# A change to a kernel

A Trainium2 kernel in raw Bass. Each change is traced through the code before it is run; then its result is given, and at the end why.

## The inputs

From the reference program:

~~~python
kernel_name = 'mk_flamingo_gated_d1_seqx_r4_667d55'
~~~

The reference program's inputs, by name, type and shape:

~~~text
x: float32 [8, 112, 256]
ctx_1024: float32 [8, 375, 256]
g_xattn: float32 [1]
g_ffn: float32 [1]
L0_xattn_Wq: float32 [256, 256]
L0_xattn_bq: float32 [256]
L0_xattn_Wk: float32 [256, 256]
L0_xattn_bk: float32 [256]
L0_xattn_Wv: float32 [256, 256]
L0_xattn_bv: float32 [256]
L0_xattn_Wo: float32 [256, 256]
L0_xattn_bo: float32 [256]
L0_ffn_gate_w: float32 [256, 8]
L0_ffn_gate_b: float32 [8]
L0_ffn_sw1: float32 [1, 256, 512]
L0_ffn_sb1: float32 [1, 512]
L0_ffn_sw2: float32 [1, 256, 256]
L0_ffn_sb2: float32 [1, 256]
L0_ffn_rw1: float32 [8, 256, 512]
L0_ffn_rb1: float32 [8, 512]
L0_ffn_rw2: float32 [8, 256, 256]
L0_ffn_rb2: float32 [8, 256]
~~~

## The kernel

This version passes the check below. Parts that the changes do not touch are left out, as marked.

~~~python
from contextlib import ExitStack
import concourse.bass as bass
from concourse import mybir
BF16 = mybir.dt.bfloat16
I32 = mybir.dt.int32
U32 = mybir.dt.uint32
F32 = mybir.dt.float32
F32R = mybir.dt.float32r
ALU = mybir.AluOpType
ACT = mybir.ActivationFunctionType
AX = mybir.AxisListType
B, S, D = 8, 112, 256
HEADS, HD = 16, 16
KC = D // 128
TOK = B * S
HALF = TOK // 2
G = 4
NG = HEADS // G
E = 9
ER = 8
F = 256
PIECES = 3
PW = 512
EPS = 1e-5
NEG = -1e30
LEAST = -3e38
PART = 128
TOP = 2
NT = TOP * TOK // PART + ER - 1
XG = 4
NV = 4
def block_kernel(nc, x, ctxT, wqT, wkT, wvT, woT, bqk, bvo, gates, gate_w, gate_b, w_all, b_routed,
                 b1_shared, b2_shared, out):
    with ExitStack() as ctx:
        def sb(name, shape, dt=F32, scope=ctx):
            return scope.enter_context(nc.sbuf_tensor(name, shape, dt))
        def sem(name):
            return ctx.enter_context(nc.semaphore(name))
        x_sb = sb("x_sb", [S, B, D])
        w_hi = sb("w_hi", [128, E * PIECES * PW], F32R)
        w_lo = sb("w_lo", [128, E * PIECES * PW], F32R)
        ident = sb("ident", [128, 128])
        ones_r = sb("ones_r", [128, 128], F32R)
        gate_cols = sb("gate_cols", [128, 2])
        tanh_gate = sb("tanh_gate", [128, 2])
        stats = sb("stats", [S, B, 6])
        meanvar = sb("meanvar", [S, B, 2])
        std = sb("std", [S, B])
        rstd = sb("rstd", [S, B])
        att = ctx.enter_context(ExitStack())
        ctxT_sb = sb("ctxT_sb", [128, KC, TOK], scope=att)
        xhatT = sb("xhatT", [128, KC, TOK], scope=att)
        wq_sb = sb("wq_sb", [128, KC, D], scope=att)
        wk_sb = sb("wk_sb", [128, KC, D], scope=att)
        wv_sb = sb("wv_sb", [128, KC, D], scope=att)
        wo_sb = sb("wo_sb", [128, KC, D], scope=att)
        bqk_sb = sb("bqk_sb", [128, 2, KC], scope=att)
        bvo_sb = sb("bvo_sb", [S, 2, D], scope=att)
        qT = sb("qT", [128, KC, TOK], scope=att)
        kT = sb("kT", [128, KC, TOK], scope=att)
        v_sb = sb("v_sb", [S, B, D], scope=att)
        mask = sb("mask", [S, S], scope=att)
        q_now = sb("q_now", [128, KC, S], scope=att)
        k_diag = sb("k_diag", [128, NG, G, 2, S], scope=att)
        v_pad = sb("v_pad", [S, HEADS // 2, 2, 2, HD], scope=att)
        raw = sb("raw", [128, PIECES, PW], scope=att)
        sc_sb = sb("sc_sb", [S, 2, G, S], scope=att)
        rowmax = sb("rowmax", [S, 2, G], scope=att)
        pT_sb = sb("pT_sb", [S, 2, G, S], scope=att)
        sums = sb("sums", [S, HEADS], scope=att)
        rsum = sb("rsum", [S, HEADS], scope=att)
        rexp = sb("rexp", [S, HEADS, HD], scope=att)
        rT_sb = sb("rT_sb", [128, KC, S], scope=att)
        oT_sb = sb("oT_sb", [128, KC, S], scope=att)
        y_sb = sb("y_sb", [S, D], scope=att)
        early = att.enter_context(ExitStack())
        xhat = sb("xhat", [S, B, D], scope=early)
        early.close()
        probs = sb("probs", [S, NG, G, S], scope=att)
        att.close()
        x2n_all = sb("x2n", [128, B * D])
        x2n = x2n_all[0:S, :].rearrange("p (b d) -> p b d", b=B)
        gw_sb = sb("gw_sb", [128, KC, ER])
        gb_sb = sb("gb_sb", [S, ER])
        b1s = sb("b1s", [128, 2 * KC])
        b1s_half = sb("b1s_half", [128, KC])
        b2s = sb("b2s", [S, D])
        bias = sb("bias", [128, 2 * F + D], F32R)
        pg = sb("pg", [S, B, ER])
        pg2 = sb("pg2", [S, B, ER])
# ... lines 91 to 93 left out
        first = sb("first", [S, B])
        hot = sb("hot", [S, TOP, B, ER])
        both = sb("both", [S, 2 * B, ER], BF16)
        iota8 = sb("iota8", [S, B, ER])
        before = sb("before", [S, S], BF16)
        ones_b = sb("ones_b", [S, 128], BF16)
        iota_j = sb("iota_j", [128, ER, 7])
# ... lines 101 to 162 left out
        x_rows = nc.dram_tensor("x_rows", [TOK, D], F32, kind="Internal").ap()
        y_rows = nc.dram_tensor("y_rows", [TOP * TOK + NT * PART, D], F32, kind="Internal").ap()
        bank = [ctx.enter_context(nc.psum_tensor(f"bank{n}", [128, 512], F32)) for n in range(8)]
        def grid(t, p, n, w):
            return t[0:p, 0:n * w].rearrange("p (n w) -> p n w", n=n)
# ... lines 168 to 180 left out
        s_wk, s_wv, s_wq, s_small, s_b, s_wo = (
            sem(n) for n in ("wk_in", "wv_in", "wq_in", "small_in", "biases_in", "wo_in"))
# ... lines 183 to 185 left out
        s_const, s_zero = sem("consts_ready"), sem("zeros_ready")
        s_k, s_kt = sem("k_projected"), sem("kT_ready")
        s_v, s_vs = sem("v_projected"), sem("v_ready")
        s_st2 = sem("meanvars_ready")
        s_st, s_stats, s_std, s_rstd, s_xh = (
            sem("stats_ready"), sem("meanvar_ready"), sem("std_ready"), sem("rstd_ready"), sem("xhat_ready"))
        s_xt, s_xts = sem("xhat_transposed"), sem("xhatT_ready")
        s_q, s_qt = sem("q_projected"), sem("qT_ready")
# ... lines 194 to 196 left out
        s_kd = [sem(f"k_diag_in{g}") for g in range(NG)]
        s_sc, s_mk, s_sh, s_ex, s_sum = (
            sem("scores_ready"), sem("scores_masked"), sem("scores_shifted"),
            sem("probs_ready"), sem("sums_ready"))
# ... lines 201 to 229 left out
        s_fin, s_out = sem("out_ready"), sem("out_stored")
        block = ctx.enter_context(nc.Block())
        def head_rows(h):
            return slice(HD * (h % 8), HD * (h % 8) + HD)
        @block.sync
        def _(sp):
            for n in range(2):
                sp.dma_start(x_sb[:, n * B // 2:(n + 1) * B // 2, :], x[:, n * B // 2:(n + 1) * B // 2, :])\
                    .then_inc(s_x[n], 16)
            sp.dma_start(bqk_sb[:, :, :], bqk).then_inc(s_small, 16)
            sp.dma_start(bvo_sb[:, :, :], bvo.partition_broadcast(S)).then_inc(s_small, 16)
            sp.dma_start(gate_cols[:, :], gates.partition_broadcast(128)).then_inc(s_small, 16)
            sp.dma_start(wv_sb[:, :, :], wvT).then_inc(s_wv, 16)
            sp.dma_start(wq_sb[:, :, :], wqT).then_inc(s_wq, 16)
            sp.dma_start(wo_sb[:, :, :], woT).then_inc(s_wo, 16)
            for j in range(PIECES):
                sp.dma_start(raw[:, j, :], w_all[j]).then_inc(s_raw[j], 16)
            def load_keys(p, g):
                for h in range(G * g, G * g + G):
                    sp.dma_start(k_diag[head_rows(h), g, h % G, :, :],
                                 kT[head_rows(h), h // 8, bass.ds(p * (2 * S), 2 * S)]).then_inc(s_kd[g], 16)
            sp.wait_ge(s_zero, 1)
            sp.wait_ge(s_kt, 2 * KC)
            for g in range(NG):
                load_keys(0, g)
            def load_weights(e, j):
                sp.wait_ge(s_wlo, PIECES * (e - 1) + j + 1)
                sp.dma_start(raw[:, j, :], w_all[bass.ds(PIECES * e + j, 1)].rearrange("a p n -> (a p) n"))\
                    .then_inc(s_raw[j], 16)
            with sp.Fori(0, B // 2 - 1) as p:
                for j in range(PIECES):
                    load_weights(2 * p + 1, j)
                for g in range(NG):
                    sp.wait_ge(s_sc, NG * (2 * p + 1) + g + 1)
                    load_keys(p + 1, g)
                    if g:
                        load_weights(2 * p + 2, g - 1)
            for e in (B - 1, B):
                for j in range(PIECES):
                    load_weights(e, j)
            sp.wait_ge(s_x2, B)
            sp.wait_ge(s_wlo, PIECES * E)
            sp.dma_start(gw_sb[:, :, :], gate_w).then_inc(s_gl, 16)
            sp.dma_start(gb_sb[:, :], gate_b.partition_broadcast(S)).then_inc(s_gl, 16)
            sp.dma_start(b_raw[:, :], b_routed).then_inc(s_b, 16)
            sp.dma_start(b1s[:, :], b1_shared).then_inc(s_b, 16)
            sp.dma_start(b2s[:, :], b2_shared.partition_broadcast(S)).then_inc(s_b, 16)
            for n in range(2):
                half = slice(n * B // 2, (n + 1) * B // 2)
                sp.wait_ge(s_xh, B + (n + 1) * B // 2)
                sp.dma_start(x_rows.rearrange("(b s) d -> s b d", s=S)[:, half, :], x2n[:, half, :])\
                    .then_inc(s_xr, 16)
            sp.wait_ge(s_brow, 2)
            sp.wait_ge(s_fc, 1)
            sp.dma_start(bias[0:ER, :].bitcast(F32), b_hi[:, :].bitcast(F32)).then_inc(s_bias, 16)
            sp.dma_start(bias[ER:2 * ER, :].bitcast(F32), b_lo[:, :].bitcast(F32)).then_inc(s_bias, 16)
            for n in range(2):
                sp.wait_ge(s_yw[n], 16 * ((NT + 1 - n) // 2))
            for b in range(B):
                sp.dma_start(y_back[:, :, b, :],
                             y_rows[0:TOP * TOK, :].rearrange("(k b s) d -> s k b d", k=TOP, s=S)[:, :, b, :])\
                    .then_inc(s_yback[b], 16)
            for b in range(B):
# ... lines 293 to 296 left out
        def _(pool):
            nc.gpsimd.memset(ident[:, :], 0.0).then_inc(s_const, 1)
            nc.gpsimd.memset(mask[:, :], 0.0).then_inc(s_const, 1)
            pool.wait_ge(s_const, 2)
            nc.gpsimd.affine_select(out=ident[:, :], in_=ident[:, :], compare_op=ALU.not_equal, fill=1.0,
                                    base=0, pattern=[[-1, 128]], channel_multiplier=1).then_inc(s_const, 1)
            nc.gpsimd.affine_select(out=mask[:, :], in_=mask[:, :], compare_op=ALU.is_ge, fill=NEG,
                                    base=0, pattern=[[-1, S]], channel_multiplier=1).then_inc(s_const, 1)
            nc.gpsimd.memset(k_diag[:, :, :, :, :], 0.0).then_inc(s_zero, 1)
            nc.gpsimd.memset(v_pad[:, :, :, :, :], 0.0).then_inc(s_const, 1)
            nc.gpsimd.memset(ones_r[:, :].bitcast(F32), 1.0).then_inc(s_const, 1)
            def split(e, j):
                    at = bass.ds(PW * (PIECES * e + j), PW)
                    pool.wait_ge(s_whi, PIECES * e + j + 1)
                    nc.gpsimd.tensor_tensor(w_lo[:, at], raw[:, j, :], w_hi[:, at], ALU.subtract)\
                        .then_inc(s_wlo, 1)
            def shift(b, g):
                pool.wait_ge(s_mk, NG * b + g + 1)
                nc.gpsimd.tensor_tensor(sc_sb[:, g % 2, :, :], sc_sb[:, g % 2, :, :],
                                        rowmax[:, g % 2, :].unsqueeze(2).to_broadcast([S, G, S]), ALU.subtract)\
                    .then_inc(s_sh, 1)
            with pool.Fori(0, B) as b:
                for g in range(NG):
                    shift(b, g)
                    if g:
                        split(b, g - 1)
            for j in range(PIECES):
                split(E - 1, j)
            pool.wait_ge(s_wlo, PIECES * E)
            pool.wait_ge(s_x2, B)
            nc.gpsimd.memset(bias[:, :].bitcast(F32), 0.0).then_inc(s_fc, 1)
            small = dict(allow_small_or_imprecise_dtypes=True)
            nc.gpsimd.iota(iota8[:, :, :], pattern=[[0, B], [1, ER]], base=0, channel_multiplier=0, **small)
# ... lines 330 to 333 left out
            nc.gpsimd.iota(row8[:, :], pattern=[[0, 1]], base=0, channel_multiplier=1, **small).then_inc(s_fc, 1)
            nc.gpsimd.iota(dump[:, :], pattern=[[-PART, NT]], base=-TOP * TOK, channel_multiplier=-1, **small)
            nc.gpsimd.iota(vals[:, :, 1], pattern=[[S, TOP * B]], base=0, channel_multiplier=1, **small)
            nc.gpsimd.memset(vals[:, :, 0], 1.0)
# ... lines 338 to 362 left out
            def gather(t):
                if t >= XG:
                    pool.wait_ge(s_xtp, t - XG + 1)
                nc.gpsimd.indirect_dma_start(
                    xg[:, t % XG, :], None, x_rows, bass.IndirectOffsetOnAxis(ap=tok_i[:, t:t + 1], axis=0),
                    bounds_check=TOK - 1).then_inc(s_xg[t % XG], 16)
            def scatter(t):
                pool.wait_ge(s_yo, t + 1)
                nc.gpsimd.indirect_dma_start(
                    y_rows, bass.IndirectOffsetOnAxis(ap=row_i[:, t:t + 1], axis=0), ye[:, t % 2, :], None,
                    bounds_check=TOP * TOK + NT * PART - 1).then_inc(s_yw[t % 2], 16)
            pool.wait_ge(s_idx, 1)
            pool.wait_ge(s_xr, 32)
            pool.wait_ge(s_us, 8)
            for t in range(NT + XG + 1):
                if t < NT:
                    gather(t)
                if t > XG:
                    scatter(t - XG - 1)
        @block.tensor
        def _(pe):
            def project(ps, w, rhs, m, n):
                for k in range(KC):
                    last = nc.tensor.matmul(ps[:, 0:HALF], w[:, k, m * 128:(m + 1) * 128],
                                            rhs[:, k, n * HALF:(n + 1) * HALF], start=(k == 0), stop=(k == KC - 1))
                return last
            pe.wait_ge(s_wk, 16)
            for n in range(2):
                pe.wait_ge(s_ctx[n], 16)
                for m in range(KC):
                    project(bank[2 * n + m], wk_sb, ctxT_sb, m, n).then_inc(s_k, 1)
            def values(p):
                if p >= 2:
                    pe.wait_ge(s_vs, p - 1)
                for b in (2 * p, 2 * p + 1):
                    for k in range(KC):
                        mm = nc.tensor.matmul(bank[6 + p % 2][0:S, (b % 2) * D:(b % 2 + 1) * D],
                                              ctxT_sb[:, k, b * S:(b + 1) * S], wv_sb[:, k, :],
                                              start=(k == 0), stop=(k == KC - 1))
                mm.then_inc(s_v, 1)
            pe.wait_ge(s_wv, 16)
            values(0)
            values(1)
            pe.wait_ge(s_const, 3)
            for n in range(2):
                for b in range(4 * n, 4 * n + 4):
                    pe.wait_ge(s_xh, b + 1)
                    for k in range(KC):
                        t = 2 * n + k
                        if b == 4 * n:
                            pe.wait_ge(s_kt, t + 1)
                        mm = nc.tensor.transpose(bank[t][:, (b % 4) * S:(b % 4 + 1) * S],
                                                 xhat[:, b, k * 128:(k + 1) * 128], ident[0:S, 0:S])
                mm.then_inc(s_xt, 1)
            pe.wait_ge(s_wq, 16)
            for n in range(2):
                pe.wait_ge(s_xts, KC * (n + 1))
                for m in range(KC):
                    if n:
                        pe.wait_ge(s_qt, m + 1)
                    project(bank[4 + m], wq_sb, xhatT, m, n).then_inc(s_q, 1)
            values(2)
            values(3)
            def scores(b, g, first):
                if g % 2 == 0:
                    pe.wait_ge(s_qn[g // 2], b + 1)
                pe.wait_ge(s_kd[g], 16 * G * (b // 2 + 1))
                if not (first and g < 2):
                    pe.wait_ge(s_mk, NG * b + g - 1)
                nc.tensor.matmul(sc_ps[g % 2], q_now[:, g // 2, :],
                                 k_diag[:, g, :, bass.ds(b % 2, 1), :].rearrange("p h o s -> p h (o s)"),
                                 start=True, stop=True).then_inc(s_sc, 1)
            def turn(b, g, first):
                pe.wait_ge(s_ex, NG * b + g + 1)
                if not (first and g < 2):
                    pe.wait_ge(s_pts, NG * b + g - 1)
                for h in range(G):
                    mm = nc.tensor.transpose(pT_ps[g % 2][:, h, :], probs[:, g, h, :], ident[0:S, 0:S])
                mm.then_inc(s_pt, 1)
            def pv(b, g, first):
                pe.wait_ge(s_pts, NG * b + g + 1)
                if g == 0:
                    pe.wait_ge(s_vp, b + 1)
                    if not first:
                        pe.wait_ge(s_on, b)
                for h in range(G):
                    pair = 2 * g + h // 2
                    at = 32 * (pair % 4)
                    mm = nc.tensor.matmul(oT_ps[at:at + 32, g // 2, :],
                                          v_pad[:, pair, h % 2, :, :].rearrange("p a d -> p (a d)"),
                                          pT_sb[:, g % 2, h, :], start=(h % 2 == 0), stop=(h % 2 == 1))
                mm.then_inc(s_pv, 1)
            def turn_rsum(b, first):
                pe.wait_ge(s_re, b + 1)
                if not first:
                    pe.wait_ge(s_rts, b)
                for k in range(KC):
                    mm = nc.tensor.transpose(rT_ps[:, k, :],
                                             rexp[:, 8 * k:8 * k + 8, :].rearrange("p a d -> p (a d)"),
                                             ident[0:S, 0:S])
                mm.then_inc(s_rt, 1)
            def out_proj(b, first):
                pe.wait_ge(s_on, b + 1)
                if first:
                    pe.wait_ge(s_wo, 16)
                    pe.wait_ge(s_vs, B // 2)
                else:
                    pe.wait_ge(s_yb, b)
                for k in range(KC):
                    mm = nc.tensor.matmul(y_ps, oT_sb[:, k, :], wo_sb[:, k, :], start=(k == 0), stop=(k == KC - 1))
                mm.then_inc(s_y, 1)
            def attend(i, now=True, before=True, last=True, first=False, second=False, third=False):
                for g in range(NG):
                    if now:
                        scores(i, g, first)
                    if last and g == 1:
                        out_proj(i - 2, third)
                    if before:
                        turn(i - 1, g, second)
                        if g:
                            pv(i - 1, g - 1, second)
                if before:
                    turn_rsum(i - 1, second)
                    pv(i - 1, NG - 1, second)
            attend(0, before=False, last=False, first=True)
            attend(1, last=False, second=True)
            attend(2, third=True)
            with pe.Fori(3, B) as i:
                attend(i)
            attend(B, now=False)
            out_proj(B - 1, False)
            for n in range(2):
                for b in range(4 * n, 4 * n + 4):
                    pe.wait_ge(s_xh, B + b + 1)
                    for k in range(KC):
                        mm = nc.tensor.transpose(bank[2 * n + k][:, (b % 4) * S:(b % 4 + 1) * S],
                                                 x2n[:, b, k * 128:(k + 1) * 128], ident[0:S, 0:S])
                mm.then_inc(s_x2t, 1)
            pe.wait_ge(s_gl, 32)
            for b in range(B):
                pe.wait_ge(s_x2t32, KC * (b // 4 + 1))
                for k in range(KC):
                    mm = nc.tensor.matmul(lg_ps[:, b, :], x2T[:, k, b * S:(b + 1) * S], gw_sb[:, k, :],
                                          start=(k == 0), stop=(k == KC - 1))
            mm.then_inc(s_lg, 1)
            SHARED = (E - 1) * PIECES * PW
            def shared_up(n):
                for m in range(KC):
                    for half in range(2):
# ... lines 512 to 522 left out
                        mm.then_inc(s_us, 1)
            pe.wait_ge(s_wlo, PIECES * E)
            pe.wait_ge(s_x2lo, 4)
            shared_up(0)
# ... lines 527 to 557 left out
            def split_product(ps, par, sel, parts_hi, parts_lo, col, width, bias_at):
                nc.tensor.matmul(ps, sel[:, par, :].to_broadcast([128, 128]), bias[:, bias_at:bias_at + width],
                                 start=True, stop=False)
                for k in range(KC):
                    rh = w_hi[:, bass.ds(col + k * width, width)]
                    rl = w_lo[:, bass.ds(col + k * width, width)]
                    nc.tensor.matmul(ps, parts_hi[:, par, k, :], rh, start=False, stop=False)
                    nc.tensor.matmul(ps, parts_hi[:, par, k, :], rl, start=False, stop=False)
                    mm = nc.tensor.matmul(ps, parts_lo[:, par, k, :], rh, start=False, stop=(k == KC - 1))
                return mm
            def turn_x(t, n, first):
                par = n % 2
                pe.wait_ge(s_xg[n], (t // XG + 1) * 16)
                if not first:
                    pe.wait_ge(s_xtl, t - 1)
                for k in range(KC):
                    mm = nc.tensor.transpose(xt_ps[par][:, k, :], xg[:, n, k * 128:(k + 1) * 128], ident[:, :])
                mm.then_inc(s_xtp, 1)
            def up(t, par, col, first):
                pe.wait_ge(s_xtl, t + 1)
                if not first:
                    pe.wait_ge(s_gg, t - 1)
                split_product(h_ps[par][:, :], par, sel_up, xT_hi, xT_lo, col, 2 * F, 0).then_inc(s_h, 1)
            def turn_g(t, par, first):
                pe.wait_ge(s_gg, t + 1)
                if not first:
                    pe.wait_ge(s_gtl, t - 1)
                for k in range(2):
                    mm = nc.tensor.transpose(gt_ps[par][:, k, :], gg[:, par, k * 128:(k + 1) * 128], ident[:, :])
                mm.then_inc(s_gt, 1)
            def down(t, par, col, first):
                pe.wait_ge(s_gtl, t + 1)
                if not first:
                    pe.wait_ge(s_yo, t - 1)
                split_product(ye_ps[par][:, 0:D], par, sel_down, gT_hi, gT_lo, col + 2 * PW, D, 2 * F).then_inc(s_ye, 1)
            def column(t):
                e = pe.value_load(tile_ei[0:1, bass.ds(t, 1)], min_val=0, max_val=ER - 1)
                return e * (PIECES * PW)
            def tile_step(t, n, first=False, second=False, third=False, more=True):
                par = n % 2
                if more:
                    turn_x(t + 1, (n + 1) % XG, first)
                up(t, par, column(t), first or second)
                if not first:
                    turn_g(t - 1, 1 - par, second or third)
                if third:
                    pe.wait_ge(s_yse, B // 2)
                if not (first or second):
                    down(t - 2, par, column(t - 2), third)
            pe.wait_ge(s_bias, 32)
# ... lines 608 to 613 left out
            tile_step(3, 3)
            with pe.Fori(XG, NT - 1, XG) as t:
                for n in range(XG):
                    tile_step(t + n, n)
            tile_step(NT - 1, 0, more=False)
            turn_g(NT - 1, 0, False)
            down(NT - 2, 1, column(NT - 2), False)
            down(NT - 1, 0, column(NT - 1), False)
        @block.scalar
        def _(act):
            act.dma_start(wk_sb[:, :, :], wkT).then_inc(s_wk, 16)
            for n in range(2):
                act.dma_start(ctxT_sb[:, :, n * HALF:(n + 1) * HALF], ctxT[:, :, n * HALF:(n + 1) * HALF])\
                    .then_inc(s_ctx[n], 16)
            nc.scalar.preload_act_table(ACT.Sqrt)
            act.wait_ge(s_small, 48)
            for n in range(2):
                for m in range(KC):
                    t = 2 * n + m
                    act.wait_ge(s_k, t + 1)
                    nc.scalar.activation(kT[:, m, n * HALF:(n + 1) * HALF], bank[t][:, 0:HALF], ACT.Identity,
                                         bias=bqk_sb[:, 1, m:m + 1]).then_inc(s_kt, 1)
            act.wait_ge(s_stats, 1)
            nc.scalar.activation(std[:, :], std[:, :], ACT.Sqrt).then_inc(s_std, 1)
            nc.scalar.activation(tanh_gate[:, :], gate_cols[:, :], ACT.Tanh).then_inc(s_tg, 1)
            for n in range(2):
                act.wait_ge(s_xt, n + 1)
                for k in range(KC):
                    nc.scalar.activation(xhatT[:, k, n * HALF:(n + 1) * HALF], bank[2 * n + k][:, 0:HALF],
                                         ACT.Copy).then_inc(s_xts, 1)
            for n in range(2):
                for m in range(KC):
                    act.wait_ge(s_q, 2 * n + m + 1)
                    nc.scalar.activation(qT[:, m, n * HALF:(n + 1) * HALF], bank[4 + m][:, 0:HALF], ACT.Identity,
                                         bias=bqk_sb[:, 0, m:m + 1]).then_inc(s_qt, 1)
            def take_queries(b, k, first=False):
                if not first:
                    act.wait_ge(s_sc, NG * (b - 1) + 2 * k + 2)
                nc.scalar.activation(q_now[:, k, :], qT[:, k, bass.ds(b * S, S)], ACT.Copy).then_inc(s_qn[k], 1)
            def take_values(b):
                for par in range(2):
                    ins = nc.scalar.activation(
                        v_pad[:, :, par, par, :],
                        v_sb[:, bass.ds(b, 1), :].rearrange("p o (a q d) -> p (o a) q d", q=2, d=HD)[:, :, par, :],
                        ACT.Copy)
                ins.then_inc(s_vp, 1)
            def exps(b, g, first):
                act.wait_ge(s_sh, NG * b + g + 1)
                if not first:
                    act.wait_ge(s_pt, NG * (b - 1) + g + 1)
                    act.wait_ge(s_sum, NG * (b - 1) + g + 1)
                nc.scalar.activation(probs[:, g, :, :], sc_sb[:, g % 2, :, :], ACT.Exp, scale=HD ** -0.5)\
                    .then_inc(s_ex, 1)
            def take_pT(b, g, first):
                act.wait_ge(s_pt, NG * b + g + 1)
                if not (first and g < 2):
                    act.wait_ge(s_pv, NG * b + g - 1)
                nc.scalar.activation(pT_sb[:, g % 2, :, :], pT_ps[g % 2], ACT.Copy).then_inc(s_pts, 1)
            def round_weights(e, j):
                act.wait_ge(s_raw[j], 16 * (e + 1))
                nc.scalar.activation(w_hi[:, bass.ds(PW * (PIECES * e + j), PW)], raw[:, j, :], ACT.Copy)\
                    .then_inc(s_whi, 1)
            def take_rT(b, first):
                act.wait_ge(s_rt, b + 1)
                if not first:
                    act.wait_ge(s_on, b)
                nc.scalar.activation(rT_sb[:, :, :], rT_ps, ACT.Copy).then_inc(s_rts, 1)
            def attend(i, now=True, before=True, more=True, first=False, second=False):
                for g in range(NG):
                    if before:
                        take_pT(i - 1, g, second)
                    if g == NG - 1 and before:
                        take_rT(i - 1, second)
                    if g == 0 and before:
                        exps(i - 1, NG - 1, second)
                    if g and now:
                        exps(i, g - 1, first)
                    if g >= 2 and more:
                        take_queries(i + 1, g - 2)
                    if g < PIECES:
                        round_weights(i, g)
                if before:
                    act.wait_ge(s_pv, NG * i)
                if now:
                    take_values(i)
            act.wait_ge(s_qt, 2 * KC)
            act.wait_ge(s_vs, B // 2)
            act.wait_ge(s_const, 6)
            for k in range(KC):
                take_queries(0, k, first=True)
            attend(0, before=False, first=True)
            attend(1, second=True)
            with act.Fori(2, B - 1) as i:
                attend(i)
            attend(B - 1, more=False)
            attend(B, now=False, more=False)
            nc.scalar.preload_act_table(ACT.Sqrt)
            act.wait_ge(s_stats, 2)
            nc.scalar.activation(std[:, :], std[:, :], ACT.Sqrt).then_inc(s_std, 1)
            nc.scalar.preload_act_table(ACT.Exp)
            for n in range(2):
                act.wait_ge(s_x2t, n + 1)
                for k in range(KC):
                    src, at = bank[2 * n + k][:, 0:HALF], slice(n * HALF, (n + 1) * HALF)
                    nc.scalar.activation(x2T[:, k, at], src, ACT.Copy).then_inc(s_x2t32, 1)
                for k in range(KC):
                    src, at = bank[2 * n + k][:, 0:HALF], slice(n * HALF, (n + 1) * HALF)
                    nc.scalar.activation(x2T_hi[:, k, at], src, ACT.Copy).then_inc(s_x2hi, 1)
            act.wait_ge(s_b, 48)
# ... lines 723 to 726 left out
            def shared_parts(t):
# ... lines 728 to 737 left out
                act.wait_ge(s_tha, t + 2)
                nc.scalar.activation(u, b, ACT.Copy, bias=1.0).then_inc(s_aa, 1)
                act.wait_ge(s_us, 2 * t + 2)
                act.wait_ge(s_aa, t + 1)
                nc.scalar.activation(b, bank[2 * m + 1][:, 0:HALF], ACT.Identity,
                                     bias=b1s[:, KC + m:KC + m + 1]).then_inc(s_bb, 1)
            def shared_high(t):
                m, at = t % 2, slice(t // 2 * HALF, (t // 2 + 1) * HALF)
                act.wait_ge(s_gs, t + 1)
                nc.scalar.activation(gs_hi[:, m, at], g_sh[:, m, at], ACT.Copy).then_inc(s_gsh, 1)
# ... lines 748 to 752 left out
            def take_x(t, par, first):
                act.wait_ge(s_xtp, t + 1)
                if not first:
                    act.wait_ge(s_h, t - 1)
                nc.scalar.activation(xT_hi[:, par, :, :], xt_ps[par], ACT.Copy).then_inc(s_xth, 1)
            def tanh_a(t, par, first):
                act.wait_ge(s_h, t + 1)
                if not first:
                    act.wait_ge(s_ug, t - 1)
                nc.scalar.activation(th[:, par, :], h_ps[par][:, 0:F], ACT.Tanh, scale=0.5).then_inc(s_th, 1)
            def take_g(t, par, first):
                act.wait_ge(s_gt, t + 1)
                if not first:
                    act.wait_ge(s_ye, t - 1)
                nc.scalar.activation(gT_hi[:, par, :, :], gt_ps[par], ACT.Copy).then_inc(s_gth, 1)
            def weigh(t, par, first):
                act.wait_ge(s_ye, t + 1)
                if not first:
                    act.wait_ge(s_yw[par], (t // 2) * 16)
                nc.scalar.activation(ye[:, par, :], ye_ps[par][:, 0:D], ACT.Copy, scale=slot_w[:, bass.ds(t, 1)])\
                    .then_inc(s_yo, 1)
            def tile_step(t, par, first=False, second=False, third=False, fourth=False, more=True, now=True):
                if now:
                    if more:
                        take_x(t + 1, 1 - par, first)
                    tanh_a(t, par, first or second)
                if not first:
                    take_g(t - 1, 1 - par, second or third)
                if not (first or second):
                    weigh(t - 2, par, third or fourth)
# ... lines 783 to 788 left out
            tile_step(3, 1, fourth=True)
            with act.Fori(4, NT - 1, 2) as t:
                tile_step(t, 0)
                tile_step(t + 1, 1)
# ... lines 793 to 796 left out
        def _(dve):
            def norm(src, dst, times):
                for b in range(B):
                    if times == 0:
                        if b % (B // 2) == 0:
                            dve.wait_ge(s_x[b // (B // 2)], 16)
                        nc.vector.bn_stats(stats[:, b, :], src[:, b, :]).then_inc(s_st, 1)
                for b in range(B):
                    dve.wait_ge(s_st, B * times + b + 1)
                    nc.vector.bn_aggr(meanvar[:, b, :], stats[:, b, :]).then_inc(s_st2, 1)
                dve.wait_ge(s_st2, B * (times + 1))
                nc.vector.tensor_scalar(std[:, :], meanvar[:, :, 1], EPS, None, ALU.add).then_inc(s_stats, 1)
                dve.wait_ge(s_std, times + 1)
                nc.vector.reciprocal(rstd[:, :], std[:, :]).then_inc(s_rstd, 1)
                dve.wait_ge(s_rstd, times + 1)
                for b in range(B):
                    nc.vector.tensor_scalar(dst[:, b, :], src[:, b, :], meanvar[:, b, 0:1], rstd[:, b:b + 1],
                                            ALU.subtract, ALU.mult).then_inc(s_xh, 1)
            norm(x_sb, xhat, 0)
            dve.wait_ge(s_small, 48)
            for p in range(B // 2):
                dve.wait_ge(s_v, p + 1)
                nc.vector.tensor_tensor(v_sb[:, 2 * p:2 * p + 2, :], grid(bank[6 + p % 2], S, 2, D),
                                        bvo_sb[:, 0:1, :].to_broadcast([S, 2, D]), ALU.add).then_inc(s_vs, 1)
            def mask_scores(g):
                for h in range(G):
                    ins = nc.vector.tensor_tensor_reduce(
                        out=sc_sb[:, g % 2, h, :], in0=sc_ps[g % 2][:, h, :], in1=mask[:, :], scale=1.0,
                        scalar=LEAST, op0=ALU.add, op1=ALU.max, accum_out=rowmax[:, g % 2, h:h + 1])
                ins.then_inc(s_mk, 1)
            def sum_probs(b, g):
                dve.wait_ge(s_ex, NG * b + g + 1)
                nc.vector.tensor_reduce(sums[:, G * g:G * g + G], probs[:, g, :, :], AX.X, ALU.add)\
                    .then_inc(s_sum, 1)
            def recip_sums(b, first):
                dve.wait_ge(s_sum, NG * (b + 1))
                nc.vector.reciprocal(rsum[:, :], sums[:, :]).then_inc(s_rs, 1)
                dve.wait_ge(s_rs, b + 1)
                if not first:
                    dve.wait_ge(s_rt, b)
                nc.vector.tensor_copy(rexp[:, :, :], rsum[:, :].unsqueeze(2).to_broadcast([S, HEADS, HD]))\
                    .then_inc(s_re, 1)
            def norm_outputs(b, first):
                dve.wait_ge(s_rts, b + 1)
                dve.wait_ge(s_pv, NG * (b + 1))
                if not first:
                    dve.wait_ge(s_y, b)
                nc.vector.tensor_tensor(oT_sb[:, :, :], oT_ps, rT_sb[:, :, :], ALU.mult).then_inc(s_on, 1)
            def residual(b):
                at = bass.ds(b, 1)
                dve.wait_ge(s_y, b + 1)
                nc.vector.tensor_tensor(y_sb[:, :], y_ps, bvo_sb[:, 1, :], ALU.add).then_inc(s_yb, 1)
                dve.wait_ge(s_yb, b + 1)
                xb = x_sb[:, at, :].rearrange("p o d -> p (o d)")
                nc.vector.scalar_tensor_tensor(out=xb, in0=y_sb[:, :], scalar=tanh_gate[0:S, 0:1], in1=xb,
                                               op0=ALU.mult, op1=ALU.add).then_inc(s_x2, 1)
                dve.wait_ge(s_x2, b + 1)
                nc.vector.bn_stats(stats[:, at, :].rearrange("p o d -> p (o d)"), xb).then_inc(s_st, 1)
            def attend(i, now=True, before=True, last=True, first=False, second=False):
                for g in range(NG):
                    if now:
                        dve.wait_ge(s_sc, NG * i + g + 1)
                    if now and g >= 2:
                        sum_probs(i, g - 2)
                    elif before and g < 2:
                        sum_probs(i - 1, g + 2)
                    if now:
                        mask_scores(g)
                    if g == 1 and before:
                        recip_sums(i - 1, second)
                    if g == 2 and last:
                        residual(i - 2)
                if before:
                    norm_outputs(i - 1, second)
            dve.wait_ge(s_tg, 1)
            dve.wait_ge(s_const, 4)
            attend(0, before=False, last=False, first=True)
            attend(1, last=False, second=True)
            with dve.Fori(2, B) as i:
                attend(i)
            attend(B, now=False)
            residual(B - 1)
            norm(x_sb, x2n, 1)
            dve.wait_ge(s_b, 48)
            nc.vector.tensor_copy(b_hi[:, :], b_raw[:, :]).then_inc(s_brow, 1)
            dve.wait_ge(s_brow, 1)
            nc.vector.tensor_tensor(b_lo[:, :], b_raw[:, :], b_hi[:, :], ALU.subtract).then_inc(s_brow, 1)
            steps = [0]
            def step(ins):
                steps[0] += 1
                ins.then_inc(s_chain, 1)
                dve.wait_ge(s_chain, steps[0])
            def over_e(t):
                return t.unsqueeze(2).to_broadcast([S, B, ER])
# ... lines 891 to 913 left out
            KB = TOP * B
# ... lines 915 to 945 left out
            def shared_low(t):
                m, at = t % 2, slice(t // 2 * HALF, (t // 2 + 1) * HALF)
                dve.wait_ge(s_gsh, t + 1)
                nc.vector.tensor_tensor(gs_lo[:, m, at], g_sh[:, m, at], gs_hi[:, m, at], ALU.subtract)\
                    .then_inc(s_gsl, 1)
# ... lines 951 to 974 left out
            def add_shared(b):
                at = bass.ds(b * D, D)
                nc.vector.scalar_tensor_tensor(out=x_flat[:, at], in0=x2n_all[0:S, at], scalar=tanh_gate[0:S, 1:2],
                                               in1=x_flat[:, at], op0=ALU.mult, op1=ALU.add).then_inc(s_xs, 1)
            def take_x(t, par, first):
                if not first:
                    dve.wait_ge(s_h, t - 1)
                nc.vector.tensor_copy(sel_up[:, par, :], e_hot[:, bass.ds(t, 1)])
                dve.wait_ge(s_xth, t + 1)
                nc.vector.tensor_tensor(xT_lo[:, par, :, :], xt_ps[par], xT_hi[:, par, :, :], ALU.subtract)\
                    .then_inc(s_xtl, 1)
            def gate(t, par, first):
                dve.wait_ge(s_th, t + 1)
                nc.vector.scalar_tensor_tensor(out=ug[:, par, :], in0=th[:, par, :], scalar=1.0,
                                               in1=h_ps[par][:, 0:F], op0=ALU.add, op1=ALU.mult).then_inc(s_ug, 1)
                dve.wait_ge(s_ug, t + 1)
                if not first:
                    dve.wait_ge(s_gt, t - 1)
                nc.vector.scalar_tensor_tensor(out=gg[:, par, :], in0=ug[:, par, :], scalar=0.5,
                                               in1=h_ps[par][:, F:2 * F], op0=ALU.mult, op1=ALU.mult).then_inc(s_gg, 1)
            def take_g(t, par, first=False):
                if not first:
                    dve.wait_ge(s_ye, t - 1)
                nc.vector.tensor_copy(sel_down[:, par, :], e_hot[:, bass.ds(t, 1)])
                dve.wait_ge(s_gth, t + 1)
                nc.vector.tensor_tensor(gT_lo[:, par, :, :], gt_ps[par], gT_hi[:, par, :, :], ALU.subtract)\
                    .then_inc(s_gtl, 1)
            def tile_step(t, par, first=False, second=False, third=False, more=True):
                if more:
                    take_x(t + 1, 1 - par, first)
                gate(t, par, first or second)
                if not first:
                    take_g(t - 1, 1 - par, second or third)
# ... lines 1008 to 1028 left out
def kernel(**inputs):
# ... lines 1030 to 1032 left out
    def rows(a):
        return np.ascontiguousarray(a.reshape(KC, 128, -1).transpose(1, 0, 2))
# ... lines 1035 to 1056 left out
    aps = [nc.dram_tensor(f"in_{n}", v.shape, F32, kind="ExternalInput").ap() for n, v in arrays.items()]
    out = nc.dram_tensor("out", (B, S, D), F32, kind="ExternalOutput").ap()
# ... lines 1059 to 1062 left out
~~~

## The check

Each version is built for the chip and then run in the instruction-level simulator with its race detector on. The run must end, and the outputs must be finite and agree with the reference within bounds. A version can fail by a data race, a semaphore race, a deadlock, NaN or inf, wrong values, a read of memory that it has not written, or a refusal by the build. The simulator fills memory that was never written with NaN and refuses most reads of bytes that still belong to an earlier tile.

## Change 1, to the kernel above

~~~diff
--- before.py
+++ after.py
@@ -40,7 +40,6 @@
         w_hi = sb("w_hi", [128, E * PIECES * PW], F32R)
         w_lo = sb("w_lo", [128, E * PIECES * PW], F32R)
         ident = sb("ident", [128, 128])
-        ones_r = sb("ones_r", [128, 128], F32R)
         gate_cols = sb("gate_cols", [128, 2])
         tanh_gate = sb("tanh_gate", [128, 2])
         stats = sb("stats", [S, B, 6])
@@ -48,35 +47,35 @@
         std = sb("std", [S, B])
         rstd = sb("rstd", [S, B])
         att = ctx.enter_context(ExitStack())
-        ctxT_sb = sb("ctxT_sb", [128, KC, TOK], scope=att)
-        xhatT = sb("xhatT", [128, KC, TOK], scope=att)
-        wq_sb = sb("wq_sb", [128, KC, D], scope=att)
-        wk_sb = sb("wk_sb", [128, KC, D], scope=att)
         wv_sb = sb("wv_sb", [128, KC, D], scope=att)
         wo_sb = sb("wo_sb", [128, KC, D], scope=att)
         bqk_sb = sb("bqk_sb", [128, 2, KC], scope=att)
         bvo_sb = sb("bvo_sb", [S, 2, D], scope=att)
         qT = sb("qT", [128, KC, TOK], scope=att)
         kT = sb("kT", [128, KC, TOK], scope=att)
-        v_sb = sb("v_sb", [S, B, D], scope=att)
+        xhat = sb("xhat", [S, B, D], scope=att)
+        v_sb = xhat
         mask = sb("mask", [S, S], scope=att)
         q_now = sb("q_now", [128, KC, S], scope=att)
-        k_diag = sb("k_diag", [128, NG, G, 2, S], scope=att)
+        k_diag = sb("k_diag", [128, NG, G, 4, S], scope=att)
         v_pad = sb("v_pad", [S, HEADS // 2, 2, 2, HD], scope=att)
         raw = sb("raw", [128, PIECES, PW], scope=att)
         sc_sb = sb("sc_sb", [S, 2, G, S], scope=att)
         rowmax = sb("rowmax", [S, 2, G], scope=att)
-        pT_sb = sb("pT_sb", [S, 2, G, S], scope=att)
         sums = sb("sums", [S, HEADS], scope=att)
         rsum = sb("rsum", [S, HEADS], scope=att)
+        probs = sb("probs", [S, NG, G, S], scope=att)
+        early = att.enter_context(ExitStack())
+        wq_sb = sb("wq_sb", [128, KC, D], scope=early)
+        wk_sb = sb("wk_sb", [128, KC, D], scope=early)
+        ctxT_sb = sb("ctxT_sb", [128, KC, TOK], scope=early)
+        xhatT = sb("xhatT", [128, KC, HALF], scope=early)
+        early.close()
+        pT_sb = sb("pT_sb", [S, 2, G, S], scope=att)
         rexp = sb("rexp", [S, HEADS, HD], scope=att)
         rT_sb = sb("rT_sb", [128, KC, S], scope=att)
         oT_sb = sb("oT_sb", [128, KC, S], scope=att)
         y_sb = sb("y_sb", [S, D], scope=att)
-        early = att.enter_context(ExitStack())
-        xhat = sb("xhat", [S, B, D], scope=early)
-        early.close()
-        probs = sb("probs", [S, NG, G, S], scope=att)
         att.close()
         x2n_all = sb("x2n", [128, B * D])
         x2n = x2n_all[0:S, :].rearrange("p (b d) -> p b d", b=B)
@@ -244,26 +243,33 @@
             sp.dma_start(wo_sb[:, :, :], woT).then_inc(s_wo, 16)
             for j in range(PIECES):
                 sp.dma_start(raw[:, j, :], w_all[j]).then_inc(s_raw[j], 16)
-            def load_keys(p, g):
+            def load_keys(p, g, first=False):
+                if not first:
+                    sp.wait_ge(s_kd[g], 16 * G * p)
                 for h in range(G * g, G * g + G):
-                    sp.dma_start(k_diag[head_rows(h), g, h % G, :, :],
+                    sp.dma_start(k_diag[head_rows(h), g, h % G, bass.ds(p % 2 * 2, 2), :],
                                  kT[head_rows(h), h // 8, bass.ds(p * (2 * S), 2 * S)]).then_inc(s_kd[g], 16)
             sp.wait_ge(s_zero, 1)
+            sp.wait_ge(s_kt, KC)
+            for p in range(2):
+                for g in range(NG):
+                    load_keys(p, g, first=(p == 0))
             sp.wait_ge(s_kt, 2 * KC)
-            for g in range(NG):
-                load_keys(0, g)
             def load_weights(e, j):
                 sp.wait_ge(s_wlo, PIECES * (e - 1) + j + 1)
                 sp.dma_start(raw[:, j, :], w_all[bass.ds(PIECES * e + j, 1)].rearrange("a p n -> (a p) n"))\
                     .then_inc(s_raw[j], 16)
-            with sp.Fori(0, B // 2 - 1) as p:
+            with sp.Fori(0, B // 2 - 2) as p:
                 for j in range(PIECES):
                     load_weights(2 * p + 1, j)
                 for g in range(NG):
                     sp.wait_ge(s_sc, NG * (2 * p + 1) + g + 1)
-                    load_keys(p + 1, g)
+                    load_keys(p + 2, g)
                     if g:
                         load_weights(2 * p + 2, g - 1)
+            for e in (B - 3, B - 2):
+                for j in range(PIECES):
+                    load_weights(e, j)
             for e in (B - 1, B):
                 for j in range(PIECES):
                     load_weights(e, j)
@@ -304,7 +310,6 @@
                                     base=0, pattern=[[-1, S]], channel_multiplier=1).then_inc(s_const, 1)
             nc.gpsimd.memset(k_diag[:, :, :, :, :], 0.0).then_inc(s_zero, 1)
             nc.gpsimd.memset(v_pad[:, :, :, :, :], 0.0).then_inc(s_const, 1)
-            nc.gpsimd.memset(ones_r[:, :].bitcast(F32), 1.0).then_inc(s_const, 1)
             def split(e, j):
                     at = bass.ds(PW * (PIECES * e + j), PW)
                     pool.wait_ge(s_whi, PIECES * e + j + 1)
@@ -386,11 +391,25 @@
                     last = nc.tensor.matmul(ps[:, 0:HALF], w[:, k, m * 128:(m + 1) * 128],
                                             rhs[:, k, n * HALF:(n + 1) * HALF], start=(k == 0), stop=(k == KC - 1))
                 return last
-            pe.wait_ge(s_wk, 16)
-            for n in range(2):
+            def keys(n):
                 pe.wait_ge(s_ctx[n], 16)
+                if n:
+                    pe.wait_ge(s_xts, KC)
                 for m in range(KC):
                     project(bank[2 * n + m], wk_sb, ctxT_sb, m, n).then_inc(s_k, 1)
+            def turn_xhat(n):
+                for b in range(4 * n, 4 * n + 4):
+                    pe.wait_ge(s_xh, b + 1)
+                    for k in range(KC):
+                        mm = nc.tensor.transpose(bank[2 * n + 2 + k][:, (b % 4) * S:(b % 4 + 1) * S],
+                                                 xhat[:, b, k * 128:(k + 1) * 128], ident[0:S, 0:S])
+                mm.then_inc(s_xt, 1)
+            def queries(n):
+                pe.wait_ge(s_xts, KC * (n + 1))
+                for m in range(KC):
+                    if n:
+                        pe.wait_ge(s_kt, KC + m + 1)
+                    project(bank[4 - 2 * n + m], wq_sb, xhatT, m, 0).then_inc(s_q, 1)
             def values(p):
                 if p >= 2:
                     pe.wait_ge(s_vs, p - 1)
@@ -400,29 +419,14 @@
                                               ctxT_sb[:, k, b * S:(b + 1) * S], wv_sb[:, k, :],
                                               start=(k == 0), stop=(k == KC - 1))
                 mm.then_inc(s_v, 1)
+            pe.wait_ge(s_wk, 16)
+            keys(0)
+            pe.wait_ge(s_const, 3)
+            turn_xhat(0)
+            pe.wait_ge(s_wq, 16)
+            queries(0)
             pe.wait_ge(s_wv, 16)
             values(0)
-            values(1)
-            pe.wait_ge(s_const, 3)
-            for n in range(2):
-                for b in range(4 * n, 4 * n + 4):
-                    pe.wait_ge(s_xh, b + 1)
-                    for k in range(KC):
-                        t = 2 * n + k
-                        if b == 4 * n:
-                            pe.wait_ge(s_kt, t + 1)
-                        mm = nc.tensor.transpose(bank[t][:, (b % 4) * S:(b % 4 + 1) * S],
-                                                 xhat[:, b, k * 128:(k + 1) * 128], ident[0:S, 0:S])
-                mm.then_inc(s_xt, 1)
-            pe.wait_ge(s_wq, 16)
-            for n in range(2):
-                pe.wait_ge(s_xts, KC * (n + 1))
-                for m in range(KC):
-                    if n:
-                        pe.wait_ge(s_qt, m + 1)
-                    project(bank[4 + m], wq_sb, xhatT, m, n).then_inc(s_q, 1)
-            values(2)
-            values(3)
             def scores(b, g, first):
                 if g % 2 == 0:
                     pe.wait_ge(s_qn[g // 2], b + 1)
@@ -430,7 +434,7 @@
                 if not (first and g < 2):
                     pe.wait_ge(s_mk, NG * b + g - 1)
                 nc.tensor.matmul(sc_ps[g % 2], q_now[:, g // 2, :],
-                                 k_diag[:, g, :, bass.ds(b % 2, 1), :].rearrange("p h o s -> p h (o s)"),
+                                 k_diag[:, g, :, bass.ds(b % 4, 1), :].rearrange("p h o s -> p h (o s)"),
                                  start=True, stop=True).then_inc(s_sc, 1)
             def turn(b, g, first):
                 pe.wait_ge(s_ex, NG * b + g + 1)
@@ -484,7 +488,19 @@
                 if before:
                     turn_rsum(i - 1, second)
                     pv(i - 1, NG - 1, second)
-            attend(0, before=False, last=False, first=True)
+            pe.wait_ge(s_kt, KC)
+            scores(0, 0, True)
+            values(1)
+            scores(0, 1, True)
+            keys(1)
+            scores(0, 2, True)
+            pe.wait_ge(s_qt, KC)
+            turn_xhat(1)
+            scores(0, 3, True)
+            queries(1)
+            values(2)
+            values(3)
+            pe.wait_ge(s_qt, 2 * KC)
             attend(1, last=False, second=True)
             attend(2, third=True)
             with pe.Fori(3, B) as i:
@@ -626,26 +642,27 @@
                 act.dma_start(ctxT_sb[:, :, n * HALF:(n + 1) * HALF], ctxT[:, :, n * HALF:(n + 1) * HALF])\
                     .then_inc(s_ctx[n], 16)
             nc.scalar.preload_act_table(ACT.Sqrt)
-            act.wait_ge(s_small, 48)
-            for n in range(2):
-                for m in range(KC):
-                    t = 2 * n + m
-                    act.wait_ge(s_k, t + 1)
-                    nc.scalar.activation(kT[:, m, n * HALF:(n + 1) * HALF], bank[t][:, 0:HALF], ACT.Identity,
-                                         bias=bqk_sb[:, 1, m:m + 1]).then_inc(s_kt, 1)
             act.wait_ge(s_stats, 1)
             nc.scalar.activation(std[:, :], std[:, :], ACT.Sqrt).then_inc(s_std, 1)
+            act.wait_ge(s_small, 48)
             nc.scalar.activation(tanh_gate[:, :], gate_cols[:, :], ACT.Tanh).then_inc(s_tg, 1)
-            for n in range(2):
+            def take_keys(n):
+                for m in range(KC):
+                    act.wait_ge(s_k, 2 * n + m + 1)
+                    nc.scalar.activation(kT[:, m, n * HALF:(n + 1) * HALF], bank[2 * n + m][:, 0:HALF], ACT.Identity,
+                                         bias=bqk_sb[:, 1, m:m + 1]).then_inc(s_kt, 1)
+            def take_xhatT(n):
                 act.wait_ge(s_xt, n + 1)
+                if n:
+                    act.wait_ge(s_q, KC)
                 for k in range(KC):
-                    nc.scalar.activation(xhatT[:, k, n * HALF:(n + 1) * HALF], bank[2 * n + k][:, 0:HALF],
+                    nc.scalar.activation(xhatT[:, k, :], bank[2 * n + 2 + k][:, 0:HALF],
                                          ACT.Copy).then_inc(s_xts, 1)
-            for n in range(2):
+            def take_qT(n):
                 for m in range(KC):
                     act.wait_ge(s_q, 2 * n + m + 1)
-                    nc.scalar.activation(qT[:, m, n * HALF:(n + 1) * HALF], bank[4 + m][:, 0:HALF], ACT.Identity,
-                                         bias=bqk_sb[:, 0, m:m + 1]).then_inc(s_qt, 1)
+                    nc.scalar.activation(qT[:, m, n * HALF:(n + 1) * HALF], bank[4 - 2 * n + m][:, 0:HALF],
+                                         ACT.Identity, bias=bqk_sb[:, 0, m:m + 1]).then_inc(s_qt, 1)
             def take_queries(b, k, first=False):
                 if not first:
                     act.wait_ge(s_sc, NG * (b - 1) + 2 * k + 2)
@@ -696,12 +713,27 @@
                     act.wait_ge(s_pv, NG * i)
                 if now:
                     take_values(i)
-            act.wait_ge(s_qt, 2 * KC)
-            act.wait_ge(s_vs, B // 2)
-            act.wait_ge(s_const, 6)
+            take_keys(0)
+            take_xhatT(0)
+            take_qT(0)
+            act.wait_ge(s_qt, KC)
             for k in range(KC):
                 take_queries(0, k, first=True)
-            attend(0, before=False, first=True)
+            take_keys(1)
+            exps(0, 0, True)
+            round_weights(0, 0)
+            take_xhatT(1)
+            exps(0, 1, True)
+            round_weights(0, 1)
+            take_queries(1, 0)
+            take_qT(1)
+            exps(0, 2, True)
+            round_weights(0, 2)
+            take_queries(1, 1)
+            act.wait_ge(s_vs, B // 2)
+            act.wait_ge(s_const, 5)
+            act.wait_ge(s_qt, 2 * KC)
+            take_values(0)
             attend(1, second=True)
             with act.Fori(2, B - 1) as i:
                 attend(i)
@@ -814,7 +846,7 @@
                                             ALU.subtract, ALU.mult).then_inc(s_xh, 1)
             norm(x_sb, xhat, 0)
             dve.wait_ge(s_small, 48)
-            for p in range(B // 2):
+            def add_bv(p):
                 dve.wait_ge(s_v, p + 1)
                 nc.vector.tensor_tensor(v_sb[:, 2 * p:2 * p + 2, :], grid(bank[6 + p % 2], S, 2, D),
                                         bvo_sb[:, 0:1, :].to_broadcast([S, 2, D]), ALU.add).then_inc(s_vs, 1)
@@ -870,7 +902,15 @@
                     norm_outputs(i - 1, second)
             dve.wait_ge(s_tg, 1)
             dve.wait_ge(s_const, 4)
-            attend(0, before=False, last=False, first=True)
+            for g in range(NG):
+                if g < 2:
+                    add_bv(g)
+                dve.wait_ge(s_sc, g + 1)
+                if g >= 2:
+                    sum_probs(0, g - 2)
+                mask_scores(g)
+            add_bv(2)
+            add_bv(3)
             attend(1, last=False, second=True)
             with dve.Fori(2, B) as i:
                 attend(i)
~~~

### Trace

1. Hunks in order.
 - `ones_r` goes. The `att` scope is reordered: `v_sb = xhat`, `k_diag` has 4 slots, `xhatT` holds one half, and `pT_sb` to `y_sb` lie over the closed `early` scope (`wq_sb`, `wk_sb`, `ctxT_sb`, `xhatT`).
 - SP: `load_keys` gains a wait on `s_kd[g]` and a slot index, two key pairs are loaded ahead, and the loop is shorter.
 - Pool: one `s_const` increment is removed.
 - PE: `keys`, `turn_xhat`, `queries` and `values` are interleaved with `scores(0, g)`, and slots go by `b % 4`.
 - ACT: `take_keys`, `take_xhatT`, `take_qT`, an unrolled batch 0, and `s_const` 5.
 - DVE: `add_bv(p)` is interleaved with `mask_scores`.

2. Space, in bytes per partition.
 - Before `att`: `w_hi` and `w_lo` 110592, `x_sb` 8192, `ident` 512, gates 16, `stats` 192, `meanvar` 64, `std` and `rstd` 64. Sum 119632.
 - `att` up to `early`: 2048+2048+16+2048+7168+7168+8192+448+896+28672+2048+6144+3584+32+64+64+7168 = 77808.
 - `early`: 2048+2048+7168+3584 = 14848. The later group is 3584+1024+896+896+1024 = 7424, which is smaller.
 - Peak 212288. The Trainium skill (SBUF) gives 224 KiB less 16 KiB scratch, so about 212,800. Slack is about 500. Rounding the small tensors up to 32 bytes adds 64, so it fits unless something unseen takes more than about 450. The buffers after `att.close()` start 512 lower than before.

3. `s_const` count: two memsets give 2, two `affine_select` give 4, `v_pad` gives 5. ACT waits 5, DVE 4, PE 3. The counts agree. No printed line reads `ones_r` any more; the omitted lines cannot be checked.

4. Do the key slots hold? Pair 0 goes to slots 0,1 and pair 1 to slots 2,3, both from columns 0:448 of `kT`. Those columns are complete at `s_kt` >= 2. The loop has p=0,1.
 - p=0 loads pair 2 into (2%2)*2 = 0 after `s_sc` >= 4+g+1, so `scores(1, g)` is done with slots 0,1.
 - p=1 loads pair 3 into slot 2 after `s_sc` >= 12+g+1, so batch 3 is done.
 - Readers use `b % 4`: batch 4 slot 0, batch 7 slot 3. These match. The maximum slice is 2+2 = 4, in bounds.

5. Can two pairs in flight satisfy one `s_kd` wait early? The skill's DMA page warns of exactly this. Pair 1 issues only after `s_kd[g]` >= 64, pair 2 after 128, pair 3 after 192. PE's waits of 64*(b//2+1) therefore each have one meaning. The added `sp.wait_ge(s_kd[g], 16 * G * p)` closes it.

6. Weights: the loop loads e=1,2 and then 3,4; the tails load 5,6 and then 7,8. Every e from 1 to 8 comes once, each guarded by `s_wlo`.

7. PSUM banks at the start.
 - `keys(0)` writes banks 0,1. `turn_xhat(0)` writes 2,3. `queries(0)` writes 4,5. `values(0)` writes 6.
 - `keys(1)` writes 2,3 after `s_xts` >= 2, so ACT has read them.
 - `turn_xhat(1)` writes 4,5 after `s_qt` >= 2.
 - `queries(1)` writes 4-2+m = 2,3 after `s_kt` >= 3+m.
 - ACT reads `bank[4 - 2 * n + m]`, the same numbers. `values(2)` waits `s_vs` >= 1 and `values(3)` waits `s_vs` >= 2.
 - Which banks `sc_ps` names is left out. The wait `s_kt` >= 2 before `scores(0, 0)` covers banks 0,1. Before batch 1, PE has seen `s_xts` >= 4 and `s_qt` >= 4, which free 2 to 5. `pv` waits on `s_vp`, itself after `s_vs` >= 4, which frees 6,7.

8. Half-size `xhatT`: `take_xhatT(1)` overwrites it after `s_q` >= 2, when `queries(0)` has finished reading. `queries(1)` waits `s_xts` >= 4. Ordered both ways.

9. Does `v_sb = xhat` destroy live data? `add_bv(0)` and `add_bv(1)` write batches 0 to 3. They wait for `s_v` 1 and 2, which PE issues after `turn_xhat(0)`; matmuls complete in program order (TensorE page), and `queries(0)` also waited on its result. `add_bv(2)` and `add_bv(3)` write batches 4 to 7 after `values(2)` and `values(3)`, which come after `turn_xhat(1)` and `queries(1)`. No early overwrite.

10. Is there a cycle in batch 0?
 - ACT: Sqrt, Tanh, `take_keys(0)`, `take_xhatT(0)`, `take_qT(0)`, queries; none needs later PE work.
 - PE: `scores(0,0)`, `values(1)`, `scores(0,1)` and `keys(1)` need `s_qn` 1, `s_kd` 64 and `s_xts` 2.
 - ACT then gets `s_k` 4, `s_sh` 1 and `exps(0,0)`.
 - DVE g=2 needs `s_sc` 3 (PE needs `s_mk` >= 1) and `s_ex` 1: met.
 - PE `turn_xhat(1)` needs `s_xh` 8, long met. ACT `take_xhatT(1)` and `exps(0,1)` follow.
 - `scores(0,3)` needs `s_mk` 2. DVE g=3 needs `s_sc` 4 and `s_ex` 2.
 - `take_queries(1,0)` needs `s_sc` 2, `take_qT(1)` needs `s_q` 4, `exps(0,2)` needs `s_sh` 3, `take_queries(1,1)` needs `s_sc` 4. `s_vs` 4 follows `add_bv(3)`.
 - Pool: `split(0, 0)` after `shift(0, 1)` needs `s_whi` 1, given after `exps(0,0)`. All progress.

11. Batch 0 to batch 1: `mask_scores(2)` rewrites `sc_sb[:, 0]` after `s_ex` >= 1, and g=3 rewrites slot 1 after `s_ex` >= 2. `attend(1)` on ACT starts with `take_pT(0, 0)` and `exps(0, 3)`, which the unrolled part did not issue. `scores(1, 0)` waits `s_mk` >= 3. No trip is lost or doubled.

12. Data readiness: `values(0)` and `values(1)` use `ctxT_sb` columns 0:448, covered by `s_ctx[0]`. `values(2)` and `values(3)` come after `keys(1)`, which waits `s_ctx[1]`. `qT` of batch 1 lies in half 0, and ACT waited `s_qt` >= 2; from batch 4 on, the later `s_qt` >= 4 holds. Same-engine reads after writes thus have their semaphore.

13. Reused `early` bytes: ACT writes `pT_sb` after `s_pt` >= 1, which PE gives after `values(3)`, the last reader of `ctxT_sb`. DVE writes `rexp` after `s_sc` >= 6, again after `values(3)`. `rT_sb`, `oT_sb` and `y_sb` come later still. The weight DMAs were waited on before use. `probs` no longer shares with `xhat`, so the early `exps(0, 0)` is safe while `turn_xhat(1)` reads.

14. After `att.close()`: `x2n` (8192) now covers `wv_sb`, `wo_sb`, `bqk_sb`, `bvo_sb` and part of `qT`. DVE writes it after `s_y` 8, so `out_proj(7)` has read `wo_sb`; `bvo_sb` is read by DVE's own earlier residual, which then waits for `s_yb` 8. `take_queries(7, k)` precedes the scores behind that `s_y`. SP and Pool writes wait on `s_x2` 8 and `s_wlo` 27. Could ACT's `x2T` or `x2T_hi` land on `raw` (now 60752 to 66896) while Pool's `split(8, j)` reads? Their declarations are left out, so this stays open as a risk and not a finding.

15. Weighing: no printed line gives a fault. The riskiest new access is `add_bv(p)` writing over `xhat`, closed by `dve.wait_ge(s_v, p + 1)` with `values` placed after the matching `turn_xhat`. Remaining doubts are the slack of about 500 bytes and unseen placements. The forecast is a pass.

Verdict before the run: it passes the check (chance of passing: 82 in 100).

### Result

The version passed the check.

## Why change 1 passed

A near version failed with a semaphore race:

~~~text
SemaphoreRace: SP (I-81) increments semaphore 133:k_diag_in0 from 64 to 80 and is not ordered after PE (I-798)'s wait for it >= 64, which can be met by SP (I-65) (incremented it to 16), SP (I-66) (incremented it to 32), SP (I-67) (incremented it to 48), SP (I-68) (incremented it to 64) and also by SP (I-66) (incremented it to 32), SP (I-67) (incremented it to 48), SP (I-68) (incremented it to 64) and this update: on hardware the wait may pass after either.
~~~

From that version to this one:

~~~diff
--- before.py
+++ after.py
@@ -244,5 +244,7 @@
             for j in range(PIECES):
                 sp.dma_start(raw[:, j, :], w_all[j]).then_inc(s_raw[j], 16)
-            def load_keys(p, g):
+            def load_keys(p, g, first=False):
+                if not first:
+                    sp.wait_ge(s_kd[g], 16 * G * p)
                 for h in range(G * g, G * g + G):
                     sp.dma_start(k_diag[head_rows(h), g, h % G, bass.ds(p % 2 * 2, 2), :],
@@ -252,5 +254,5 @@
             for p in range(2):
                 for g in range(NG):
-                    load_keys(p, g)
+                    load_keys(p, g, first=(p == 0))
             sp.wait_ge(s_kt, 2 * KC)
             def load_weights(e, j):
~~~

The easiest place to break is `s_kd[g]`, now that SP issues two key pairs without waiting for any score. In the near version `load_keys(1, 0)` followed with no wait. The message shows I-81 raising `k_diag_in0` from 64 to 80 while PE (I-798) waits for >= 64. I-65 to I-68 can meet that wait, and so can I-66, I-67, I-68 and I-81. I-65's keys might then be missing when `scores` reads `k_diag`.

The added `sp.wait_ge(s_kd[g], 16 * G * p)` makes pair 1 wait for 64, pair 2 for 128 and pair 3 for 192. PE's `16 * G * (b // 2 + 1)` then has one set of increments per value. The deciding rule, that a wait must not be reachable by different increments, comes from the message. The Trainium skill (DMA page) gives the same hazard for two DMAs in flight on one semaphore.

The slots hold by `bass.ds(p % 2 * 2, 2)` against `bass.ds(b % 4, 1)`: pair 2 takes slots 0 and 1 only after `s_sc` reaches 4 + g + 1. Writing `v_sb` over `xhat` is kept right by `dve.wait_ge(s_v, p + 1)`, with each pair of `values` placed after the `turn_xhat` that reads those batches.

The trace in hindsight. The forecast was right. Step 5 decided it: it named the early `s_kd` wait, counted 64, 128 and 192, and closed it with the very line the near version lacks. Steps 4 and 9 closed the other main risks, slot reuse and the `xhat` overlay.

Recounted: the peak is 212288 bytes with about 500 left, weights run 1 to 8, and the constants count reaches 5.

Steps 3, 7 and 14 partly rested on left-out lines: readers of `ones_r`, the banks of `sc_ps`, and where `x2T` lands. The pass settles that the build found room and that the checker saw no conflict there; it settles nothing about the chip.

To carry over. When a change loads a second batch ahead on a semaphore whose partial counts a consumer waits for, check that each later batch is issued only after the earlier batch's full count or after the consumer's wait for that count, and that slot reuse waits for the last reader.
